# A change to a kernel

A Trainium2 kernel in raw Bass. Each change is traced through the code before it is run; then its result is given, and at the end why.

## The inputs

From the reference program:

~~~python
kernel_name = 'mk_conv_attn_hybrid_d2_conv_nchw256_r4_4fe627'
~~~

The reference program's inputs, by name, type and shape:

~~~text
x: float32 [4, 64, 16, 16]
L0_conv_wq: float32 [8, 64]
L0_conv_bq: float32 [8]
L0_conv_wk: float32 [8, 64]
L0_conv_bk: float32 [8]
L0_conv_wv: float32 [8, 64]
L0_conv_bv: float32 [8]
L0_conv_wo: float32 [64, 8]
L0_conv_bo: float32 [64]
L1_attn_Wcq: float32 [64, 24]
L1_attn_q_norm_w: float32 [24]
L1_attn_Wq_nope: float32 [24, 512]
L1_attn_Wq_rope: float32 [24, 256]
L1_attn_Wckv: float32 [64, 32]
L1_attn_kv_norm_w: float32 [32]
L1_attn_Wk_nope: float32 [32, 512]
L1_attn_Wv: float32 [32, 512]
L1_attn_Wk_rope: float32 [64, 16]
L1_attn_W_imp: float32 [64, 1]
L1_attn_Wsel_k: float32 [64, 768]
L1_attn_Wsel_v: float32 [64, 512]
L1_attn_Wwin_k: float32 [64, 768]
L1_attn_Wwin_v: float32 [64, 512]
L1_attn_Wgate: float32 [64, 3]
L1_attn_Wproj: float32 [512, 64]
L1_ffn_U_i: float32 [64, 64]
L1_ffn_V_i: float32 [64, 64]
L1_ffn_b_i: float32 [64]
L1_ffn_U_f: float32 [64, 64]
L1_ffn_V_f: float32 [64, 64]
L1_ffn_b_f: float32 [64]
L1_ffn_U_c: float32 [64, 64]
L1_ffn_V_c: float32 [64, 64]
L1_ffn_b_c: float32 [64]
L1_ffn_U_o: float32 [64, 64]
L1_ffn_V_o: float32 [64, 64]
L1_ffn_b_o: float32 [64]
~~~

## The kernel

This version passes the check below. Parts that the changes do not touch are left out, as marked.

~~~python
from contextlib import ExitStack
import concourse.bass as bass
from concourse import mybir
F32 = mybir.dt.float32
BF16 = mybir.dt.bfloat16
ALU = mybir.AluOpType
ACT = mybir.ActivationFunctionType
AX = mybir.AxisListType
NB, CH, T = 4, 64, 256
INNER = 8
NH, NOPE, ROPE, VD = 16, 32, 16, 32
HD = NOPE + ROPE
RQ, RKV = 24, 32
WINDOW, KEEP = 32, 128
NP = NH // 2
TB = T // 128
MAXROW, ROPEROW = 32, 48
NGRP = NH // 4
# ... lines 19 to 22 left out
PLACED = {"wqa": (QROW, KROW), "wqb": (QROW, KROW), "wk1": (KROW, 128), "wwa": (0, KROW), "wwb": (0, KROW),
          "wsa": (0, KROW), "wsb": (0, KROW), "wkr": (0, KROW), "wv1": (KROW, 128), "wwv": (0, CH), "wsv": (0, CH)}
FIRST = ("pair", "ident", "wqk", "bqk", "wv2", "wo9", "bv9")
AWAKE = 3
STEPS = 8
def conv_attn_lstm(nc, d, out):
    with ExitStack() as ctx:
        def sb(name, shape, dt=F32):
            return ctx.enter_context(nc.sbuf_tensor(name, shape, dt))
        def sem(name):
            return ctx.enter_context(nc.semaphore(name))
        c = {k: sb("w_" + k, [128 if k in PLACED else d[k].shape[0], *d[k].shape[1:]]) for k in d if k != "x"}
# ... lines 35 to 41 stand in the diff
        v_half = sb("v_half", [128, 3, CH])
        xc = sb("xc", [128, 2, T])
        yc = sb("yc", [128, 2, T])
        qc, kc = sb("qc", [CH, 2, T]), sb("kc", [CH, 2, T])
        bnc = sb("bnc", [128, 2, 6])
# ... lines 47 to 75 left out
        gate = sb("gate", [128, NB, 3])
        diag = sb("diag", [128, NB * TB, 128])
        eqs = cpt[:, :, :, :].rearrange("p a k n -> p a (k n)")
        rank = sb("rank", [128, NB * TB])
        sel = sb("sel", [128, NB, TB])
# ... lines 81 to 92 stand in the diff
        VS = sb("VS", [128, NH, VD + 1])
        ra, rb = sb("ra", [128, 3, T]), sb("rb", [128, 3, T])
        nm = sb("nm", [128, NH, 4])
        cm = sb("cm", [32, NH])
        mx = sb("mx", [128, NP, 128])
        et = sb("et", [128, 3, 512])
        etc = sb("etc", [128, NH, 32])
# ... lines 100 to 102 left out
        oT = sb("oT", [128, NGRP, 128])
        xn2T = sb("xn2T", [CH + 1, T + STEPS, NB])
        x2T = diag[0:CH, :, :].rearrange("p (b t) n -> p b (t n)", b=NB)
        y = cp[0:CH, 0:NB, :]
        hh = sb("hh", [128, 2 * STEPS, NB])
        hs = sb("hs", [CH, 2, STEPS, NB])
        half = sb("half", [CH, STEPS, NB])
# ... lines 110 to 116 stand in the diff
        S = {n: sem(n) for n in names}
        block = ctx.enter_context(nc.Block())
        later = [k for k in c if k not in FIRST]
        nf, nw = len(FIRST), len(later)
        D = {}
        A_ = {"exp": 0, "cpt1": 9, "cpt3": 10, "gate": 11}
        E_BANK, P_BANK = (6, 7, 0, 1), (2, 3, 4, 5)
        def projections(qb):
            q, keys = slice(128 * qb, 128 * qb + 128), slice(0, 128 * qb + 128)
            w = lambda k, p, n: [c[k][:, i, :] for i in range(p, p + n)]
# ... lines 127 to 133 stand in the diff
                                  slice(0, KEEP)))
                if p % n1 == 0:
                    units.append(("plain", K1[:, p:p + n1, keys], w("wk1", p, n1), [], tok_b[:, keys], keys))
            return units
        def value_units(qb):
            x = tok_b[:, 128 * qb:128 * qb + 128]
            return [(V1[:, qb], x, c["wv1"]), (VW[:, qb], x, c["wwv"]), (VS[:, :, :], xs_b[:, :], c["wsv"])]
        UNITS, VALUES = [projections(qb) for qb in range(TB)], [value_units(qb) for qb in range(TB)]
        ND = [len(u) for u in UNITS]
        NR = [sum(k != "plain" for k, *_ in u) for u in UNITS]
# ... lines 144 to 149 stand in the diff
        P_SLOTS, M_SLOTS = 7, 8
        E_SLOT = P_SLOTS + M_SLOTS
        MT_SLOTS, EC_SLOTS = (E_SLOT - 2, E_SLOT + 1), (E_SLOT - 1, E_SLOT + 3)
        def unit_slot(qb, n):
            return n * P_SLOTS // ND[qb]
# ... lines 155 to 161 stand in the diff
            return b * per_batch[qb] + qb * NB * per_batch[0]
        def same(qb, b, n):
            return before(qb, b, (n, n))
        def turned(qb, b):
            return same(qb, b, NGRP) + qb
        @block.sync
        def _(sp):
# ... lines 169 to 171 left out
            for k in FIRST:
# ... lines 173 to 180 left out
        def _(pool):
            made = [0]
            def const(ins):
                made[0] += 1
                ins.then_inc(S["pool_c"], 1)
                pool.wait_ge(S["pool_c"], made[0])
            const(nc.gpsimd.memset(idle16[:, :], 0.0))
            const(nc.gpsimd.memset(oT[:, :, :], 0.0))
            const(nc.gpsimd.memset(x1_all[:, 0:TB, :], 0.0))
            nc.gpsimd.memset(osum[:, :, :, :], 0.0).then_inc(S["oc_ready"], 1)
            pool.wait_ge(S["oc_ready"], 1)
            for k, (r0, r1) in PLACED.items():
                t = krw if k == "wkr" else c[k]
                if r0 > 0:
                    const(nc.gpsimd.memset(t[0:r0], 0.0))
                if r1 < 128:
                    const(nc.gpsimd.memset(t[r1:128], 0.0))
            const(nc.gpsimd.memset(tok[:, :, ONEROW:KROW], 1.0))
# ... lines 199 to 206 stand in the diff
            const(nc.gpsimd.memset(hh[:, :, :], 0.0))
            const(nc.gpsimd.memset(scan[:, :], 0.0))
            const(nc.gpsimd.memset(xn2T[0:CH, T:T + STEPS, :], 0.0))
            const(nc.gpsimd.memset(half[:, :, :], 0.5))
            nc.gpsimd.memset(hs[:, 0, :, :], 0.0).then_inc(S["hs_ready"], 1)
            nc.gpsimd.memset(hs[:, 1, :, :], 0.0).then_inc(S["hs_ready"], 1)
            const(nc.gpsimd.memset(scan[:, 1:13:3], 1.0))
            const(nc.gpsimd.memset(scan[:, 17:29:3], 1.0))
            D["const"] = made[0]
            def stage(b):
# ... lines 217 to 223 stand in the diff
                    cols = len(wa) * (at.stop - at.start)
# ... lines 225 to 243 stand in the diff
                    outputs(b, 0)
                stage(b + 1)
                if outputs:
                    outputs(b, 1)
                for n in range(NGRP):
                    pool.wait_ge(S["o_free"], same(qb, b, NGRP) + n + 1)
                    pool.wait_ge(S["ot_ready"], turned(qb, b) + max(n, 1))
                    part = [oprod[:, n % 2, 4 * j:4 * j + 4, :].rearrange("p h v -> p (h v)") for j in range(3)]
                    nc.gpsimd.tensor_tensor(osum[:, n % 2, 0, :], part[0], part[1], ALU.add).then_inc(S["pool"], 1)
                    pool.wait_ge(S["pool"], same(qb, b, NGRP) + n + 1)
                    nc.gpsimd.tensor_tensor(osum[:, n % 2, 1, :], osum[:, n % 2, 0, :], part[2],
                                            ALU.add).then_inc(S["oc_ready"], 1)
                    if outputs and n == 1:
                        outputs(b, 2)
            def chunk_outputs(k, u):
# ... lines 259 to 263 left out
                nc.gpsimd.tensor_tensor(y[:, :, cols], x2T[:, :, cols],
                                        hs[:, u % 2, :, :].rearrange("p t b -> p b t"),
                                        ALU.add).then_inc(S["y_done"], 1)
            pool.wait_ge(S["tok_ready"], 1)
            nc.gpsimd.tensor_copy(tok_b[:, :], tokT[:, 0, :]).then_inc(S["staged"], 1)
            const(nc.gpsimd.tensor_copy(tokT[:, NB, :], tokT[:, 0, :]))
            pool.wait_ge(S["xs_ready"], 1)
            nc.gpsimd.tensor_copy(xs_b[:, :], xsT[:, 0, :]).then_inc(S["staged"], 1)
            const(nc.gpsimd.tensor_copy(xsT[:, NB, :], xsT[:, 0, :]))
# ... lines 273 to 275 left out
            with pool.Fori(0, NB) as b:
                attention(b, 1, lambda b, u: chunk_outputs(b * (SLOTS // STEPS), u))
                chunk_outputs(b * (SLOTS // STEPS), 3)
# ... lines 279 to 283 left out
        def _(dve):
            count = [0]
            def inc(ins):
                ins.then_inc(S["dve"], 1)
                count[0] += 1
                return count[0]
# ... lines 290 to 306 left out
            for j in range(2):
                n = inc(v.bn_aggr(mvc[:, j, :], bnc[:, j, :]))
            after(n)
            inc(v.tensor_copy(gsum[:, 0:2], mvc[:, :, 0]))
            link(v.tensor_tensor(gtmp[:, :], mvc[:, :, 0], mvc[:, :, 0], ALU.mult))
            D["gsum"] = inc(v.tensor_tensor(gsum[:, 2:4], mvc[:, :, 1], gtmp[:, :], ALU.add))
            dve.wait_ge(S["w_first"], 16 * nf)
            inc(v.tensor_copy(ident16[:, :], ident[:, :]))
# ... lines 315 to 318 left out
            link(v.tensor_scalar(gtmp[:, :], gtmp[:, :], 1e-5, None, ALU.add))
            rsqrt(grstd[:, :], gtmp[:, :], 2)
            for j in range(2):
                D["yc"] = inc(v.tensor_scalar(yc[:, j, :], xc[:, j, :], grp[:, j:j + 1], grstd[:, j:j + 1],
                                              ALU.subtract, ALU.mult))
            dve.wait_ge(S["pe"], PE["wvo"])
            D["wvo"] = inc(v.tensor_copy(wvo[:, :], bank[2][:, 0:CH]))
            dve.wait_ge(S["pe"], PE["qk"])
            inc(v.tensor_scalar(qc[:, :, :], bank[0][0:CH, :].rearrange("p (j n) -> p j n", j=2), c["bqk"][:, 0:1],
                                None, ALU.add))
            D["qk"] = inc(v.tensor_scalar(kc[:, :, :], bank[1][0:CH, :].rearrange("p (j n) -> p j n", j=2),
                                          c["bqk"][:, 1:2], None, ALU.add))
            dve.wait_ge(S["pe"], PE["vw"])
            for h in range(2):
                inc(v.tensor_copy(vw[:, :, :].rearrange("p (j h k) n -> p j h k n", j=2, h=2)[:, :, h],
                                  bank[3 + h][:, 0:4 * CH].rearrange("p (j k n) -> p j k n", j=2, n=CH)))
            link(v.tensor_copy(cst[:, :], bank[6][:, 0:CH]))
            for j in range(2):
                for t in range(TB):
                    src = bank[5][:, 256 * j + 128 * t:256 * j + 128 * t + 128].rearrange("p (h c) -> p h c", h=2)
                    D["xtok"] = inc(v.tensor_tensor(
                        x1[:, 4 * j + t:4 * j + t + 3:2, :], src,
                        cst[:, :].unsqueeze(1).broadcast_to([128, 2, CH]), ALU.add))
            for e in range(4):
                dve.wait_ge(S["pe"], PE[f"energy{e}"])
                src = bank[E_BANK[e]][:, :].rearrange("p (a n) -> p a n", a=2)
                D[f"cmax{e}"] = inc(v.tensor_reduce(cmax[:, 2 * e:2 * e + 2], src, AX.X, ALU.max, negate=True))
            for e in range(2):
                dve.wait_ge(S["pe"], PE[f"ptr{2 * e}"])
                D[f"cpt{2 * e}"] = inc(v.tensor_copy(
                    cpt[:, 4 * e:4 * e + 2, :, :],
# ... lines 350 to 355 stand in the diff
            inc(v.tensor_scalar(v_half[:, 1:3, :], c["v3"][:, 1:3, :], 0.25, None, ALU.mult))
            inc(v.tensor_scalar(v_half[:, 0, :], c["v3"][:, 0, :], 0.5, None, ALU.mult))
            inc(v.tensor_copy(krw[CH:KROW, :, :], c["wkr"][CH:KROW, :, :]))
            inc(v.tensor_scalar(krw[0:CH, :, :], c["wkr"][0:CH, :, :], 1.0 / NH, None, ALU.mult))
# ... lines 360 to 364 left out
            link(v.tensor_tensor(x1[:, :, :], x1[:, :, :], tmp[:, :, :], ALU.add))
            def layer_norm(dst, src, first, every):
                blocks = list(range(first, NB * TB, every))
                for i, a in enumerate(blocks):
                    n = inc(v.bn_stats(bn[:, i, :], src[:, a, :]))
                after(n)
                for i in range(len(blocks)):
                    n = inc(v.bn_aggr(mv[:, i, :], bn[:, i, :]))
                after(n)
                m = len(blocks)
                link(v.tensor_scalar(vare[:, 0:m], mv[:, 0:m, 1], 1e-5, None, ALU.add))
                rsqrt(rstd[:, 0:m], vare[:, 0:m], m)
                for i, a in enumerate(blocks):
                    n = inc(v.tensor_scalar(dst[:, a, :], src[:, a, :], mv[:, i, 0:1], rstd[:, i:i + 1],
# ... lines 379 to 381 left out
            for e in range(2):
                dve.wait_ge(S["pe"], PE[f"xnT{e}"])
                D["xnT"] = inc(v.tensor_copy(tokT[0:CH, 2 * e:2 * e + 2, :],
# ... lines 385 to 389 left out
            inc(v.tensor_reduce(ssq[:, 0, :], sq[:, :, 0:RQ], AX.X, ALU.add))
            link(v.tensor_reduce(ssq[:, 1, :], sq[:, :, RQ:IMP], AX.X, ALU.add))
            inc(v.tensor_scalar(ssq[:, 0, :], ssq[:, 0, :], 1.0 / RQ, 1e-6, ALU.mult, ALU.add))
            link(v.tensor_scalar(ssq[:, 1, :], ssq[:, 1, :], 1.0 / RKV, 1e-6, ALU.mult, ALU.add))
            rsqrt(rms[:, :, :].rearrange("p k a -> p (k a)"), ssq[:, :, :].rearrange("p k a -> p (k a)"), 16)
            inc(v.tensor_tensor(tok[:, :, QROW:ONEROW], cat[:, :, CQ:CKV],
                                rms[:, 0, :].unsqueeze(2).broadcast_to([128, 8, RQ]), ALU.mult))
            D["cqn"] = inc(v.tensor_tensor(tok[:, :, KROW:128], cat[:, :, CKV:IMP],
# ... lines 398 to 427 left out
            link(v.tensor_reduce(gm1[:, :], gate[:, :, :], AX.X, ALU.add))
# ... lines 429 to 433 left out
            for a in range(8):
                D["psel"] = inc(v.tensor_scalar(diag[:, a, :], c["iota"][:, :], pos[:, a % 2, a // 2:a // 2 + 1],
                                                sel[:, a // 2, a % 2:a % 2 + 1], ALU.is_equal, ALU.mult))
            dve.wait_ge(S["pe"], PE["selT"])
            dve.wait_ge(S["pool_c"], D["const"])
# ... lines 439 to 441 left out
            def residual(b, qb):
                dve.wait_ge(S["y_ready"], same(qb, b, 1) + qb + 1)
                v.tensor_tensor(x2_all[:, TB * b + qb, :], x1_all[:, TB * b + qb, :], bank[AUX][:, 0:CH],
                                ALU.add).then_inc(S["x2_done"], 1)
            def attention(b, qb, steps):
                nseg = 3 + qb
                u = 0
                def rotate(n):
                    nonlocal u
                    kind, dst, wa, _, x, at = UNITS[qb][n]
                    g, w = len(wa), at.stop - at.start
                    src = unit_bank(qb, n)
                    dve.wait_ge(S["pjd_ready"], before(qb, b, ND) + n + 1)
                    if kind == "plain":
                        dve.wait_ge(S["rp_done"], before(qb, b, NR) + 1)
                        v.tensor_tensor(dst, src[:, :].rearrange("p (g n) -> p g n", g=g),
                                        krp[:, at].unsqueeze(1).broadcast_to([128, g, w]),
                                        ALU.add).then_inc(S["pjd_free"], 1)
                        return
                    if u >= 3:
                        dve.wait_ge(S["rp_done"], before(qb, b, NR) + u - 2)
                    A, B, a_, b_ = (t.rearrange("p (g n) -> p g n", g=g) for t in (
                        src[:, 0:g * w], src[:, T:T + g * w], ra[:, u % 3, 0:g * w], rb[:, u % 3, 0:g * w]))
                    C, R = (t[:, at].unsqueeze(1).broadcast_to([128, g, w]) for t in (c["cos"], c["sin"]))
                    v.tensor_tensor(a_, A, C, ALU.mult)
                    v.tensor_tensor(b_, B, R, ALU.mult).then_inc(S["pjd_free"], 1)
# ... lines 468 to 474 stand in the diff
                    half_nm = nm[:, 8 * e:8 * e + 8, :]
                    if qb == 1:
                        if e == 0:
                            dve.wait_ge(S["cn_ready"], b + 1)
                            v.tensor_reduce(cm[:, :], bank[AUX][0:32, :].rearrange("p (h n) -> p h n", n=32), AX.X,
                                            ALU.max).then_inc(S["cn_free"], 1)
                        v.tensor_tensor(half_nm[:, :, 1], half_nm[:, :, 0], half_nm[:, :, 1],
                                        ALU.max).then_inc(S["cn_free"], 1)
                        if e == 0:
                            dve.wait_ge(S["cn_free"], b * 5 + 1)
                        v.tensor_tensor(half_nm[0:32, :, 3], half_nm[0:32, :, 3], cm[:, 8 * e:8 * e + 8],
                                        ALU.max).then_inc(S["cn_free"], 1)
                        dve.wait_ge(S["cn_free"], b * 5 + 3 + 2 * e)
                    v.tensor_scalar(mx[:, 4 * e:4 * e + 4, :].rearrange("p g (f r) -> p (g f) r", f=2)[
                        :, :, MAXROW:MAXROW + 3], half_nm[:, :, nseg - 3:nseg], -1.0, None,
# ... lines 490 to 496 stand in the diff
                    dve.wait_ge(S["pv_done"], same(qb, b, NH) + 4 * n + 4)
                    O = bank[OUT + n % 2][:, 0:12 * (VD + 1)].rearrange("p (a n) -> p a n", n=VD + 1)
                    v.reciprocal(orec[:, n % 2, :], O[:, :, VD]).then_inc(S["dve"], 1)
                    dve.wait_ge(S["dve"], D["attn"][qb] + b * 2 * NGRP + 2 * n + 1)
                    v.tensor_tensor(ow[:, n % 2, :].rearrange("p (j h) -> p j h", j=3),
                                    orec[:, n % 2, :].rearrange("p (j h) -> p j h", j=3),
                                    gate[:, b, :].unsqueeze(2).broadcast_to([128, 3, 4]),
                                    ALU.mult).then_inc(S["dve"], 1)
                    dve.wait_ge(S["dve"], D["attn"][qb] + b * 2 * NGRP + 2 * n + 2)
                    if n >= 2:
                        dve.wait_ge(S["oc_ready"], same(qb, b, NGRP) + n)
                    v.tensor_tensor(oprod[:, n % 2, :, :], O[:, :, 0:VD],
                                    ow[:, n % 2, :].unsqueeze(2).broadcast_to([128, 12, VD]),
                                    ALU.mult).then_inc(S["o_free"], 1)
                def slot(t):
                    if t == 2:
                        residual(b, qb)
                    for n in range(ND[qb]):
                        if unit_slot(qb, n) == t:
                            rotate(n)
                    for h in range(NH):
                        if max_slot(h) == t:
                            maxima(h)
                            if h % 8 == 7:
# ... lines 521 to 528 stand in the diff
                    if t > 0:
                        slot(t - 1)
                    if steps:
                        steps[1](b * SLOTS, t)
                slot(SLOTS - 1)
            def tail(qb):
                residual(NB, qb)
                dve.wait_ge(S["x2_done"], (NB + 1) * (qb + 1))
                D["xn2"].append(layer_norm(xn, x2, qb, TB))
                cols = slice(128 * qb, 128 * qb + 128)
# ... lines 539 to 547 left out
            def step_end(t, s):
# ... lines 549 to 551 left out
                v.tensor_tensor_scan(bank[CELL][0:CH, 0:12], scan[:, 0:12], scan[:, 16:28], 0.0, ALU.mult,
                                     ALU.add).then_inc(S["c_new"], 1)
# ... lines 554 to 556 left out
                v.scalar_tensor_tensor(out=hh[0:CH, slot, :], in0=scan[:, 30:42:3], scalar=1.0,
                                       in1=bank[CELL][0:CH, 16:20], op0=ALU.add, op1=ALU.mult).then_inc(S["h_ready"], 1)
# ... lines 559 to 561 left out
            count[0] += NB * 2 * NGRP
            tail(0)
            D["attn"].append(count[0])
            dve.wait_ge(S["pool_c"], D["const"])
            v.memset(bank[CELL][0:CH, 0:12], 0.0).then_inc(S["h_ready"], 1)
            with dve.Fori(0, NB) as b:
                chunk = lambda t: b * (SLOTS // STEPS)
                attention(b, 1, (step_start, step_end))
            count[0] += NB * 2 * NGRP
# ... lines 571 to 575 left out
                    step_start(k * STEPS, s)
                    step_end(k * STEPS, s)
        @block.scalar
        def _(act):
            a_ = nc.scalar
            for k in later:
                r0, r1 = PLACED.get(k, (0, d[k].shape[0]))
                act.dma_start(c[k][r0:r1], d[k][...]).then_inc(S["w_ready"], 16)
            for e in range(4):
                act.wait_ge(S["dve"], D[f"cmax{e}"])
                for i in range(2):
                    a = 2 * e + i
                    a_.activation(cp[:, a, :], bank[E_BANK[e]][:, 256 * i:256 * i + 256], ACT.Exp,
                                  bias=cmax[:, a:a + 1], accum_out=csum[:, a:a + 1]).then_inc(S["act"], 1)
            for e in range(2):
                act.wait_ge(S["pe"], PE[f"ptr{2 * e + 1}"])
                a_.activation(cpt[:, 4 * e + 2:4 * e + 4, :, :],
# ... lines 593 to 595 left out
            a_.activation(gate[:, :, :], gsm[:, :, :], ACT.Exp, scale=1.0 / T).then_inc(S["act"], 1)
            def ot_copy(b, qb, g):
                act.wait_ge(S["ot_ready"], turned(qb, b) + g + 2)
                a_.activation(oT[:, g % NGRP, :], bank[AUX][:, 0:128], ACT.Copy).then_inc(S["ot_done"], 1)
            def attention(b, qb, step):
                def keep():
                    act.wait_ge(S["rp_done"], before(qb, b, NR) + NR[qb])
                    a_.activation(ks_kept[:, b, :, :], KS[:, :, :], ACT.Copy).then_inc(S["kept"], 1)
# ... lines 604 to 612 stand in the diff
                def values(m):
                    act.wait_ge(S["pja_ready"], before(qb, b, NV) + m + 1)
                    if qb == 0 and m < 2:
                        r, kept = ((0, v1_kept), (128 - WINDOW, vw_kept))[m]
                        a_.activation(kept[:, b], bank[AUX][r:, :].rearrange("p (h v) -> p h v", v=VD),
                                      ACT.Copy).then_inc(S["kept"], 1)
                    a_.activation(VALUES[qb][m][0][:, :, 0:VD], bank[AUX][:, :].rearrange("p (h v) -> p h v", v=VD),
# ... lines 620 to 626 stand in the diff
                    cols = 128 * (3 + qb)
                    act.wait_ge(S["st_ready"], same(qb, b, NH) + h + 1)
                    if h >= 3:
                        act.wait_ge(S["pv_done"], same(qb, b, NH) + h - 2)
                    a_.activation(et[:, h % 3, 0:cols], bank[(h + 1) % RING][:, 0:cols], ACT.Exp,
                                  scale=SCALE).then_inc(S["ex_done"], 1)
                def corner(e):
                    act.wait_ge(S["ec_ready"], b * 2 + e + 1)
                    a_.activation(etc[96:128, 8 * e:8 * e + 8, :],
                                  bank[AUX][96:128, 0:256].rearrange("p (h n) -> p h n", n=32),
                                  ACT.Exp, scale=SCALE).then_inc(S["ec_done"], 1)
                for t in range(SLOTS):
                    if step:
                        step(b * SLOTS, t)
                    if t == 1:
                        ot_copy(b, qb, -1)
                    if 0 <= t - FIRST_VALUES < NV[qb]:
                        values(t - FIRST_VALUES)
# ... lines 645 to 652 left out
                    if E_SLOT <= t < E_SLOT + NH:
                        exponentials(t - E_SLOT)
                    for g in range(NGRP - 1):
                        if out_slot(g) == t:
                            ot_copy(b, qb, g)
            def gates(src, n):
                dst = scan[:, 2:2 + 14 * n].rearrange("p (g x) -> p g x", g=n)[:, :, 0:12:3]
                a_.activation(dst, src.rearrange("p (g b) -> p g b", g=n), ACT.Tanh).then_inc(S["t_gate"], 1)
# ... lines 661 to 664 left out
            def step_alone(t, s, outputs_before):
# ... lines 666 to 668 left out
                a_.activation(scan[:, 30:42:3], bank[2 + s // STEPS][0:CH, 4 * (s % STEPS):4 * (s % STEPS) + 4], ACT.Tanh)
# ... lines 670 to 690 left out
        def _(pe):
            mm, tr = nc.tensor.matmul, nc.tensor.transpose
            def part(out, lhsT, rhs, start):
                return mm(out, lhsT, rhs, start=start, stop=True, skip_group_check=True)
# ... lines 695 to 704 left out
            pe.wait_ge(S["w_first"], 16 * nf)
# ... lines 706 to 716 left out
            for a in range(8):
                b, kb = a // 2, a % 2
# ... lines 719 to 747 left out
            def token_transposes(src, rows, banks, names, sem_done):
                for e in range(2):
                    for i in range(4):
                        n = tr(bank[banks[e]][0:rows, 128 * i:128 * i + 128], src[:, 4 * e + i, :], ident[:, :])
                    if sem_done is None:
# ... lines 753 to 760 left out
            pe.wait_ge(S["w_ready"], 16 * nw)
# ... lines 762 to 767 left out
            pe.wait_ge(S["pool_c"], D["const"])
# ... lines 769 to 773 left out
            for a in range(8):
                n = part(bank[a // 4][:, 128 * (a % 4):128 * (a % 4) + 128], ones[:, :], diag[:, a, :], a % 4 == 0)
# ... lines 776 to 778 left out
            part(bank[2][:, 0:NB], c["lt"][:, :], sel[:, :, 0], True)
            part(bank[2][:, NB:2 * NB], c["lt"][:, :], sel[:, :, 1], False)
            done("pos", part(bank[2][:, NB:2 * NB], ones[:, :], sel[:, :, 0], False))
            keep_awake(8, bank[6])
            pe.wait_ge(S["dve"], D["psel"])
            for a in range(8):
                n = part(bank[3][0:CH, KEEP * (a // 2):KEEP * (a // 2) + KEEP], xn[:, a, :], diag[:, a, :], a == 0)
            done("selT", n)
            def out_t(b, qb, g):
                pe.wait_ge(S["oc_ready"], same(qb, b, NGRP) + g + 2)
                if g >= 1:
                    pe.wait_ge(S["ot_done"], turned(qb, b) + g + 1)
                elif g == 0 and qb == 0:
                    pe.wait_ge(S["mta_done"], same(qb, b, 2) + 2)
                tr(bank[AUX][:, 0:128], osum[:, g % 2, 1, :], ident[:, :]).then_inc(S["ot_ready"], 1)
            def project_out(b, qb):
                pe.wait_ge(S["ot_done"], turned(qb, b) + 1)
                for g in range(NGRP):
                    last = mm(bank[AUX][:, 0:CH], oT[:, g, :], c["wproj"][:, g, :], start=g == 0, stop=g == NGRP - 1)
                last.then_inc(S["y_ready"], 1)
            def attention(b, qb, step):
                q, nk = slice(128 * qb, 128 * qb + 128), 128 * (qb + 1)
                def project(n):
                    kind, _, wa, wb, x, at = UNITS[qb][n]
                    o, w = unit_bank(qb, n), at.stop - at.start
                    if n >= RING:
                        pe.wait_ge(S["pjd_free"], before(qb, b, ND) + n - RING + 1)
                    for i in range(len(wa)):
                        last = part(o[:, w * i:w * i + w], wa[i], x, i == 0)
                    for i in range(len(wb)):
                        last = part(o[:, T + w * i:T + w * i + w], wb[i], x, False)
                    last.then_inc(S["pjd_ready"], 1)
                def values_in(m):
                    if m == 0:
                        pe.wait_ge(S["x2_done"], same(qb, b, 1) + qb + 1)
                    else:
# ... lines 815 to 841 stand in the diff
                    pe.wait_ge(S["mx_ready"], same(qb, b, 2) + e + 1)
                    if e == 0:
                        pe.wait_ge(S["pja_free"], before(qb, b, NV) + NV[qb])
                    elif qb == 0:
                        pe.wait_ge(S["mta_done"], same(qb, b, 2) + 1)
                    else:
                        pe.wait_ge(S["ec_done"], b * 2 + 1)
# ... lines 849 to 873 stand in the diff
                    g = h // 4
                    pe.wait_ge(S["ex_done"], same(qb, b, NH) + h + 1)
                    if h % 8 == 0 and qb == 1:
# ... lines 877 to 882 stand in the diff
                    for kb in range(qb + 1):
                        part(o[0], e[kb], V1[:, kb, h, :], kb == 0)
                    part(o[1], e[qb + 1], VS[:, h, :], True)
                    last = part(o[2], e[qb + 2], VW[:, qb, h, :], True)
                    if qb == 1:
                        last = part(o[2][0:32, :], etc[96:128, h, :], VW[96:128, 0, h, :], False)
                    last.then_inc(S["pv_done"], 1)
                pe.wait_ge(S["staged"], same(qb, b, 2) + 2)
                for t in range(SLOTS):
                    if step:
                        step(b * SLOTS, t)
                    for n in range(ND[qb]):
                        if unit_slot(qb, n) == t:
                            project(n)
                    if t == 1:
                        out_t(b, qb, -1)
                    if t == 2:
# ... lines 900 to 918 stand in the diff
                pe.wait_ge(S["ot_done"], turned(qb, b) + NGRP)
            def tail(qb):
                out_t(NB, qb, -1)
                project_out(NB, qb)
                pe.wait_ge(S["x2_done"], (NB + 1) * (qb + 1))
                for i, src in enumerate((x2, xn)):
# ... lines 925 to 927 left out
                    for b in range(NB):
                        n = tr(bank[1 - i][0:CH, 128 * b:128 * b + 128], src[:, TB * b + qb, :], ident[:, :])
                    n.then_inc(S["tail"], 1)
                pe.wait_ge(S["tail_done"], 2 * qb + 2)
            def gate_inputs(o, first, gates):
                n = len(gates)
                for i, g in enumerate(gates):
                    part(o[0:CH, 0:4 * n * STEPS].rearrange("p (t g b) -> p t g b", g=n, b=NB)[:, :, i, :],
                         u_half[:, g, :], xn2T[:, bass.ds(first, STEPS), :], i == 0)
            def state_part(o, s, gates):
                for i, g in enumerate(gates):
                    at = 4 * (len(gates) * (s % STEPS) + i)
                    last = part(o[0:CH, at:at + 4], v_half[:, g, :], hh[:, (s - 1) % (2 * STEPS), :], False)
                return last
# ... lines 942 to 999 left out
    for n, src, one in (("ww", "Wwin_k", 2), ("ws", "Wsel_k", 1)):
# ... lines 1001 to 1042 left out
~~~

## The check

Each version is built for the chip and then run in the instruction-level simulator with its race detector on. The run must end, and the outputs must be finite and agree with the reference within bounds. A version can fail by a data race, a semaphore race, a deadlock, NaN or inf, wrong values, a read of memory that it has not written, or a refusal by the build. The simulator fills memory that was never written with NaN and refuses most reads of bytes that still belong to an earlier tile.

## Change 1, to the kernel above

~~~diff
--- before.py
+++ after.py
@@ -35,7 +35,9 @@
         ident, ones = c["ident"], c["ones"]
         idle16 = sb("idle16", [128, 512], BF16)
         ident16 = sb("ident16", [128, 128], BF16)
+        swap16 = sb("swap16", [128, 128], BF16)
         masks16 = sb("masks16", [128, 4, 128], BF16)
+        swapped16 = sb("swapped16", [128, 4, 128], BF16)
         corner16 = sb("corner16", [128, 2, 32], BF16)
         krw = sb("krw", [128, 2, 128])
         u_half = sb("u_half", [CH + 1, 3, CH])
@@ -81,12 +83,13 @@
         pos = sb("pos", [128, TB, NB])
         xsT = sb("xsT", [128, NB + 1, KEEP])
         tok_b, xs_b = sb("tok_b", [128, T]), sb("xs_b", [128, KEEP])
-        QT = sb("QT", [128, NP, 2, T])
+        QT = sb("QT", [128, NP, T])
         K1, KW = (sb(n, [128, NP, T]) for n in ("K1", "KW"))
         KS = sb("KS", [128, NP, KEEP])
         krp = sb("krp", [128, T])
         ks_kept = sb("ks_kept", [128, NB, NP, KEEP])
-        kw_kept = sb("kw_kept", [128, NB, NP, WINDOW])
+        kw_kept = sb("kw_kept", [128, NB, NP, 2, WINDOW])
+        kw_pad = sb("kw_pad", [128, NP, 2, WINDOW])
         v1_kept = cpt[:, :, :, :].rearrange("p a k n -> p (a k n)").rearrange("p (b h v) -> p b h v", b=NB, h=NH)
         vw_kept = cp[128 - WINDOW:, :, :].rearrange("p a n -> p (a n)").rearrange("p (b h v) -> p b h v", b=NB, h=NH)
         V1, VW = (sb(n, [128, TB, NH, VD + 1]) for n in ("V1", "VW"))
@@ -110,7 +113,7 @@
         scan = sb("scan", [CH, 56])
         bank = [ctx.enter_context(nc.psum_tensor(f"bank{i}", [128, 512], F32)) for i in range(8)]
         names = """w_first w_ready x_ready dve act pe pool pool_c staged pjd_ready pjd_free pja_ready pja_free rp_done
-            sm_ready sm_free cn_ready cn_free mx_ready mt_ready mtv_done mta_done x2_done q_low
+            sm_ready sm_free cn_ready cn_free mx_ready mt_ready mtv_done mta_done x2_done kw_half
             hs_ready st_ready ex_done ec_ready ec_done pv_done o_free oc_ready ot_ready ot_done
             y_ready kept restored tok_ready xs_ready h_ready g_in o_in t_gate c_new t_cell hc_ready
             y_done out_done tail tail_done""".split()
@@ -127,7 +130,7 @@
             units = [("rope", krp[:, keys].unsqueeze(1), [krw[:, 0, :]], [krw[:, 1, :]], tok_b[:, keys], keys)]
             n1 = 512 // keys.stop
             for p in range(0, NP, 2):
-                units.append(("query", QT[:, p:p + 2, :, q], w("wqa", p, 2), w("wqb", p, 2), tok_b[:, q], q))
+                units.append(("query", QT[:, p:p + 2, q], w("wqa", p, 2), w("wqb", p, 2), tok_b[:, q], q))
                 units.append(("rope", KW[:, p:p + 2, q], w("wwa", p, 2), w("wwb", p, 2), tok_b[:, q], q))
                 if qb == 0:
                     units.append(("rope", KS[:, p:p + 2, :], w("wsa", p, 2), w("wsb", p, 2), xs_b[:, :],
@@ -144,6 +147,11 @@
         NV = [len(u) for u in VALUES]
         NG = [(n - 1) // NGRP for n in NR]
         RING, AUX, OUT, CELL, GATES = 3, 3, 4, 6, 7
+        S_BANKS = (0, 1, 2, 4, 5)
+        def score_bank(h):
+            return bank[S_BANKS[h % 5]]
+        def free_after(k):
+            return max(h for h in range(NH) if S_BANKS[h % 5] == k) + 1
         def unit_bank(qb, n):
             return bank[(n - ND[qb]) % RING]
         SLOTS = T // TB // NB
@@ -155,7 +163,9 @@
         def max_slot(h):
             return P_SLOTS + h * M_SLOTS // NH
         def out_slot(g):
-            return E_SLOT + 4 * g + 6
+            return E_SLOT + 4 * g + 7
+        def out_values(n):
+            return min(E_SLOT + 4 * n + 5, SLOTS - 1)
         FIRST_VALUES = 3
         RESTORE_SLOTS = (0, 1, 2, 6)
         def before(qb, b, per_batch):
@@ -199,8 +209,8 @@
             const(nc.gpsimd.memset(xsT[CH:128, :, :], 1.0))
             const(nc.gpsimd.memset(xn2T[CH:CH + 1, :, :], 1.0))
             const(nc.gpsimd.memset(mx[:, :, :], 0.0))
-            const(nc.gpsimd.memset(QT[64:128, :, 0, :], 0.0))
-            const(nc.gpsimd.memset(QT[0:64, :, 1, :], 0.0))
+            const(nc.gpsimd.memset(kw_kept[64:128, :, :, 0, :], 0.0))
+            const(nc.gpsimd.memset(kw_kept[0:64, :, :, 1, :], 0.0))
             const(nc.gpsimd.memset(V1[:, :, :, VD:VD + 1], 1.0))
             const(nc.gpsimd.memset(VW[:, :, :, VD:VD + 1], 1.0))
             const(nc.gpsimd.memset(VS[:, :, VD:VD + 1], 1.0))
@@ -217,7 +227,7 @@
                 nc.gpsimd.tensor_copy(tok_b[:, :], tokT[:, b, :]).then_inc(S["staged"], 1)
                 nc.gpsimd.tensor_copy(xs_b[:, :], xsT[:, b, :]).then_inc(S["staged"], 1)
             def attention(b, qb, outputs=None):
-                u = q = 0
+                u = 0
                 for n, (kind, dst, wa, _, x, at) in enumerate(UNITS[qb]):
                     if kind == "plain":
                         continue
@@ -225,19 +235,13 @@
                     pool.wait_ge(S["pjd_free"], before(qb, b, ND) + n + 1)
                     src = [t[:, u % 3, 0:cols].rearrange("p (g n) -> p g n", g=len(wa)) for t in (ra, rb)]
                     u += 1
-                    if kind == "query":
-                        q += 1
-                        nc.gpsimd.tensor_tensor(dst[0:64, :, 0, :], src[0][0:64], src[1][0:64],
-                                                ALU.add).then_inc(S["q_low"], 1)
-                        pool.wait_ge(S["q_low"], same(qb, b, NGRP) + q)
-                        nc.gpsimd.tensor_tensor(dst[64:128, :, 1, :], src[0][64:128], src[1][64:128],
-                                                ALU.add).then_inc(S["rp_done"], 1)
-                        pool.wait_ge(S["rp_done"], before(qb, b, NR) + u)
-                    else:
-                        nc.gpsimd.tensor_tensor(dst, src[0], src[1], ALU.add).then_inc(S["rp_done"], 1)
+                    nc.gpsimd.tensor_tensor(dst, src[0], src[1], ALU.add).then_inc(S["rp_done"], 1)
                 if qb == 0:
                     pool.wait_ge(S["rp_done"], before(qb, b, NR) + NR[qb])
-                    nc.gpsimd.tensor_copy(kw_kept[:, b, :, :], KW[:, :, 128 - WINDOW:128]).then_inc(S["kept"], 1)
+                    for i in range(2):
+                        r = slice(64 * i, 64 * i + 64)
+                        nc.gpsimd.tensor_copy(kw_kept[r, b, :, i, :], KW[r, :, 128 - WINDOW:128]).then_inc(S["kw_half"], 1)
+                        pool.wait_ge(S["kw_half"], 2 * b + i + 1)
                 pool.wait_ge(S["pja_ready"], before(qb, b, NV) + NV[qb])
                 pool.wait_ge(S["pjd_ready"], before(qb, b, ND) + ND[qb])
                 if outputs:
@@ -350,6 +354,10 @@
                     bank[P_BANK[2 * e]][:, :].rearrange("p (a k n) -> p a k n", a=2, k=2)))
             dve.wait_ge(S["w_ready"], 16 * nw)
             inc(v.tensor_copy(masks16[:, :, :], c["masks"][:, :, :]))
+            for i in range(2):
+                here, there = slice(64 * i, 64 * i + 64), slice(64 - 64 * i, 128 - 64 * i)
+                inc(v.tensor_copy(swapped16[here, :, :], c["masks"][there, :, :]))
+                inc(v.tensor_copy(swap16[here, :], ident[there, :]))
             inc(v.tensor_copy(corner16[:, :, :], c["corner"][:, :, :]))
             inc(v.tensor_scalar(u_half[:, 1:3, :], c["u3"][:, 1:3, :], 0.5, None, ALU.mult))
             inc(v.tensor_copy(u_half[:, 0, :], c["u3"][:, 0, :]))
@@ -468,7 +476,7 @@
                     u += 1
                 def maxima(h):
                     dve.wait_ge(S["sm_ready"], same(qb, b, NH) + h + 1)
-                    v.tensor_reduce(nm[:, h, 0:nseg], bank[h % RING][:, 0:128 * nseg].rearrange(
+                    v.tensor_reduce(nm[:, h, 0:nseg], score_bank(h)[:, 0:128 * nseg].rearrange(
                         "p (s n) -> p s n", s=nseg), AX.X, ALU.max).then_inc(S["sm_free"], 1)
                 def minus_max(e):
                     dve.wait_ge(S["sm_free"], same(qb, b, NH) + 8 * e + 8)
@@ -490,7 +498,7 @@
                         ALU.mult).then_inc(S["mx_ready"], 1)
                 def max_rows(e):
                     dve.wait_ge(S["mt_ready"], same(qb, b, 2) + e + 1)
-                    v.tensor_copy(QT[MAXROW:MAXROW + 3, 4 * e:4 * e + 4, 0, 128 * qb:128 * qb + 128],
+                    v.tensor_copy(QT[MAXROW:MAXROW + 3, 4 * e:4 * e + 4, 128 * qb:128 * qb + 128],
                                   bank[AUX][MAXROW:MAXROW + 3, :].rearrange("p (g n) -> p g n", g=4)
                                   ).then_inc(S["mtv_done"], 1)
                 def outputs(n):
@@ -521,8 +529,9 @@
                                 minus_max(h // 8)
                     if t in MT_SLOTS:
                         max_rows(MT_SLOTS.index(t))
-                    if t >= E_SLOT + 4 and (t - E_SLOT) % 4 == 0:
-                        outputs((t - E_SLOT) // 4 - 1)
+                    for n in range(NGRP):
+                        if out_values(n) == t:
+                            outputs(n)
                 for t in range(SLOTS):
                     if steps:
                         steps[0](b * SLOTS, t)
@@ -604,9 +613,10 @@
                 def restore(t):
                     if t == 0:
                         act.wait_ge(S["pjd_ready"], before(qb, b, ND) + 1)
-                        act.wait_ge(S["kept"], NB * 4)
+                        act.wait_ge(S["kept"], NB * 3)
+                        act.wait_ge(S["kw_half"], NB * 2)
                     dst, src = ((KS[:, :, :], ks_kept[:, b, :, :]),
-                                (KW[:, :, 128 - WINDOW:128], kw_kept[:, b, :, :]),
+                                (kw_pad[:, :, :, :], kw_kept[:, b, :, :, :]),
                                 (V1[:, 0, :, 0:VD], v1_kept[:, b]),
                                 (VW[128 - WINDOW:, 0, :, 0:VD], vw_kept[:, b]))[RESTORE_SLOTS.index(t)]
                     a_.activation(dst, src, ACT.Copy).then_inc(S["restored"], 1)
@@ -620,7 +630,7 @@
                                   ACT.Copy).then_inc(S["pja_free"], 1)
                 def max_rows(e):
                     act.wait_ge(S["mtv_done"], same(qb, b, 2) + e + 1)
-                    a_.activation(QT[64 + MAXROW:64 + MAXROW + 3, 4 * e:4 * e + 4, 1, 128 * qb:128 * qb + 128],
+                    a_.activation(QT[64 + MAXROW:64 + MAXROW + 3, 4 * e:4 * e + 4, 128 * qb:128 * qb + 128],
                                   bank[AUX][64 + MAXROW:64 + MAXROW + 3, :].rearrange("p (g n) -> p g n", g=4),
                                   ACT.Copy).then_inc(S["mta_done"], 1)
                 def exponentials(h):
@@ -815,27 +825,40 @@
                         pe.wait_ge(S["pja_free"], before(qb, b, NV) + m)
                     _, x, w = VALUES[qb][m]
                     mm(bank[AUX][:, :], x, w[:, :], start=True, stop=True).then_inc(S["pja_ready"], 1)
-                def scores(h):
-                    Q, p, o = QT[:, h // 2, h % 2, q], h // 2, bank[h % RING]
-                    if h % 4 == 0:
-                        pe.wait_ge(S["rp_done"], before(qb, b, NR) + 1 + NG[qb] * (h // 4 + 1))
-                    if h == 0 and qb == 1:
+                def masked(h, out, mask, sem_last):
+                    r = slice(64 * (h % 2), 64 * (h % 2) + 64)
+                    part(out, ident16[r, :], masks16[r, mask, :], False)
+                    last = part(out, swap16[r, :], swapped16[r, mask, :], False)
+                    if sem_last:
+                        last.then_inc(S[sem_last], 1)
+                def scores(p):
+                    pair = (2 * p, 2 * p + 1)
+                    if p % 2 == 0:
+                        pe.wait_ge(S["rp_done"], before(qb, b, NR) + 1 + NG[qb] * (p // 2 + 1))
+                    if p == 0 and qb == 1:
                         pe.wait_ge(S["restored"], b * 4 + 4)
-                    if h < RING:
-                        pe.wait_ge(S["pjd_free"], before(qb, b, ND) + ND[qb] - RING + 1 + h)
-                    else:
-                        pe.wait_ge(S["sm_free"], same(qb, b, NH) + h - RING + 1)
-                    part(o[:, 0:nk], Q, K1[:, p, 0:nk], True)
-                    part(o[:, nk:nk + 128], Q, KS[:, p, :], False)
-                    part(o[:, nk + 128:nk + 256], Q, KW[:, p, q], False)
-                    part(o[:, nk - 128:nk], ident16[:, :], masks16[:, 0, :], False)
-                    part(o[:, nk + 128:nk + 256], ident16[:, :], masks16[:, 2, :], False).then_inc(S["sm_ready"], 1)
+                    if p == 0:
+                        pe.wait_ge(S["pjd_free"], before(qb, b, ND) + ND[qb] - RING + 2)
+                    elif p == 1:
+                        pe.wait_ge(S["pjd_free"], before(qb, b, ND) + ND[qb])
+                        pe.wait_ge(S["o_free"], same(qb, b, NGRP))
+                    if p >= 2:
+                        pe.wait_ge(S["sm_free"], same(qb, b, NH) + 2 * p + 1 - 4)
+                    for key, o_at in ((K1, slice(0, nk)), (KS, slice(nk, nk + 128)), (KW, slice(nk + 128, nk + 256))):
+                        at = slice(0, nk) if key is K1 else slice(0, 128) if key is KS else q
+                        for h in pair:
+                            r = slice(64 * (h % 2), 64 * (h % 2) + 64)
+                            part(score_bank(h)[:, o_at], QT[r, p, q], key[r, p, at], key is K1)
+                    for h in pair:
+                        masked(h, score_bank(h)[:, nk - 128:nk], 0, None)
+                    for h in pair:
+                        masked(h, score_bank(h)[:, nk + 128:nk + 256], 2, "sm_ready")
                 def corner():
                     pe.wait_ge(S["pja_free"], before(qb, b, NV) + NV[qb])
                     pe.wait_ge(S["rp_done"], before(qb, b, NR) + NR[qb])
                     for h in range(NH):
                         o = bank[AUX][0:32, 32 * h:32 * h + 32]
-                        part(o, QT[:, h // 2, h % 2, 128:160], KW[:, h // 2, 96:128], h == 0)
+                        part(o, QT[:, h // 2, 128:160], kw_pad[:, h // 2, h % 2, :], h == 0)
                     part(bank[AUX][0:32, :].rearrange("p (h n) -> p h n", n=32), ident16[0:32, 0:32],
                          corner16[0:32, 0:1, :].broadcast_to([32, NH, 32]), False).then_inc(S["cn_ready"], 1)
                 def max_transposes(e):
@@ -849,25 +872,28 @@
                     for p in range(4):
                         last = tr(bank[AUX][:, 128 * p:128 * p + 128], mx[:, 4 * e + p, :], ident[:, :])
                     last.then_inc(S["mt_ready"], 1)
-                def scores_t(h):
-                    Q, p, o = QT[:, h // 2, h % 2, q], h // 2, bank[(h + 1) % RING]
-                    if h % 8 == 0:
-                        pe.wait_ge(S["mta_done"], same(qb, b, 2) + h // 8 + 1)
-                    if h < RING:
-                        pe.wait_ge(S["sm_free"], same(qb, b, NH) + NH - RING + 1 + h)
-                    else:
-                        pe.wait_ge(S["ex_done"], same(qb, b, NH) + h - RING + 1)
-                    for kb in range(qb + 1):
-                        part(o[:, 128 * kb:128 * kb + 128], K1[:, p, 128 * kb:128 * kb + 128], Q, kb == 0)
-                    part(o[:, nk:nk + 128], KS[:, p, :], Q, False)
-                    part(o[:, nk + 128:nk + 256], KW[:, p, q], Q, False)
-                    part(o[:, nk - 128:nk], ident16[:, :], masks16[:, 1, :], False)
-                    part(o[:, nk + 128:nk + 256], ident16[:, :], masks16[:, 3, :], False).then_inc(S["st_ready"], 1)
+                def scores_t(p):
+                    pair = (2 * p, 2 * p + 1)
+                    if p % 4 == 0:
+                        pe.wait_ge(S["mta_done"], same(qb, b, 2) + p // 4 + 1)
+                    if p < 2:
+                        pe.wait_ge(S["sm_free"], same(qb, b, NH) + max(free_after((h + 1) % RING) for h in pair))
+                    if p >= 1:
+                        pe.wait_ge(S["ex_done"], same(qb, b, NH) + 2 * p + 1 - RING + 1)
+                    blocks = [(K1, slice(128 * kb, 128 * kb + 128), 128 * kb) for kb in range(qb + 1)]
+                    for key, at, o_at in blocks + [(KS, slice(0, 128), nk), (KW, q, nk + 128)]:
+                        for h in pair:
+                            r = slice(64 * (h % 2), 64 * (h % 2) + 64)
+                            part(bank[(h + 1) % RING][:, o_at:o_at + 128], key[r, p, at], QT[r, p, q], o_at == 0)
+                    for h in pair:
+                        masked(h, bank[(h + 1) % RING][:, nk - 128:nk], 1, None)
+                    for h in pair:
+                        masked(h, bank[(h + 1) % RING][:, nk + 128:nk + 256], 3, "st_ready")
                 def corner_t(e):
                     pe.wait_ge(S["mta_done"], same(qb, b, 2) + e + 1)
                     for h in range(8 * e, 8 * e + 8):
                         o = bank[AUX][96:128, 32 * (h % 8):32 * (h % 8) + 32]
-                        part(o, KW[:, h // 2, 96:128], QT[:, h // 2, h % 2, 128:160], h % 8 == 0)
+                        part(o, kw_pad[:, h // 2, h % 2, :], QT[:, h // 2, 128:160], h % 8 == 0)
                     part(bank[AUX][96:128, 0:256].rearrange("p (h n) -> p h n", n=32), ident16[96:128, 96:128],
                          corner16[96:128, 1:2, :].broadcast_to([32, 8, 32]), False).then_inc(S["ec_ready"], 1)
                 def values(h):
@@ -877,6 +903,8 @@
                         pe.wait_ge(S["ec_done"], b * 2 + h // 8 + 1)
                     if h % 4 == 0 and g >= 2:
                         pe.wait_ge(S["o_free"], same(qb, b, NGRP) + g - 1)
+                    elif h % 4 == 0:
+                        pe.wait_ge(S["sm_free"], same(qb, b, NH) + NH)
                     o = [bank[OUT + g % 2][:, (4 * j + h % 4) * (VD + 1):(4 * j + h % 4 + 1) * (VD + 1)]
                          for j in range(3)]
                     e = [et[:, h % 3, 128 * i:128 * i + 128] for i in range(4)]
@@ -900,19 +928,21 @@
                         project_out(b, qb)
                     if 0 <= t - FIRST_VALUES < NV[qb]:
                         values_in(t - FIRST_VALUES)
-                    for h in range(NH):
-                        if max_slot(h) == t:
-                            scores(h)
+                    for p in range(NP):
+                        if max_slot(2 * p) == t:
+                            scores(p)
                     if t == P_SLOTS + 2 and qb == 1:
                         corner()
                     if t in MT_SLOTS:
                         max_transposes(MT_SLOTS.index(t))
                     if t in EC_SLOTS and qb == 1:
                         corner_t(EC_SLOTS.index(t))
-                    if E_SLOT <= t < E_SLOT + NH:
-                        scores_t(t - E_SLOT)
-                    if E_SLOT < t <= E_SLOT + NH:
-                        values(t - E_SLOT - 1)
+                    if E_SLOT <= t < E_SLOT + NH and (t - E_SLOT) % 2 == 0:
+                        scores_t((t - E_SLOT) // 2)
+                    if E_SLOT + 2 <= t:
+                        values(t - E_SLOT - 2)
+                    if t == E_SLOT + NH:
+                        values(NH - 1)
                     for g in range(NGRP - 1):
                         if out_slot(g) == t:
                             out_t(b, qb, g)
~~~

### Trace

1. Hunks in order.
- New bf16 `swap16`, `swapped16`.
- `QT` loses its half axis; `kw_kept` gains one; `kw_pad` is new.
- Semaphore `q_low` becomes `kw_half`.
- The query unit's `dst` becomes `QT[:, p:p + 2, q]`.
- `S_BANKS`, `score_bank`, `free_after` are new: scores over banks 0, 1, 2, 4, 5.
- `out_slot` moves to +7; `out_values` is new.
- Pool zeroes halves of `kw_kept` instead of `QT`; the query add is one instruction; the `kw_kept` copy is two.
- DVE builds the swapped tiles; `maxima`, `max_rows`, `outputs` change index or slot.
- ACT: `kept` target NB*3, new `kw_half` wait, restore into `kw_pad`, `max_rows` index.
- PE: scores by pairs on 64 rows, masks in two parts, corners from `kw_pad`, a new `sm_free` wait in `values`, new slots.

2. Space per partition: `QT` −8192 bytes, `kw_kept` +4096, `kw_pad` +2048, `swap16` +256, `swapped16` +1024. The net is −768, so space closes.

3. Do split masks give the full mask? For an even head, `ident16[0:64]` sends mask rows 0..63 to output rows 0..63. `swap16[0:64]` holds `ident[64:128]`, so row k has its one at column k+64, and `swapped16[0:64]` holds mask rows 64..127. Together all 128 output rows get their mask once. The odd head is the mirror. The four DVE copies have one SBUF input each and start at partition 0 or 64. They follow `dve.wait_ge(S["w_ready"], 16 * nw)`; `ident` is in FIRST. PE later waits for `D["psel"]`, a later DVE count, before any score.

4. Pair scores. Head 2p reads rows 0:64 of `QT` and the key, head 2p+1 rows 64:128. Formerly the other half of Q was zero, so the product is the same. The key list is K1 with start true, then KS and KW with start false. By the Trainium skill's PSUM page, the start clears bits over the whole bank; the later parts overwrite fresh columns, and the masks add. Each head has its own bank, so one start cannot clear its partner.

5. Can two row tiles meet in one bank, which that page forbids? Within a pair the banks differ: p=0 has 0,1; p=1 has 2,4; p=2 has 5,0. All matmuls of one head, masks included, use its own row half. Bank 0 passes from head 0 (low) to head 5 (high) behind `sm_free`: p=2 waits 2*2+1-4 = 1, exactly head 0's maximum. At p=7, head 15 reuses head 10's bank; the wait is 11, which is right. Head 14 reuses head 9's, covered too.

6. First use of the banks. Units end on banks 0, 1, 2 for n = ND-3, ND-2, ND-1. p=0 waits `pjd_free` ND-1, freeing 0 and 1; p=1 waits ND, freeing 2. Bank 4 at p=1 and 5 at p=2 follow `o_free >= same(qb, b, NGRP)`, which counts every earlier DVE read of the output banks. For the very first batch, ACT's `cpt` copy from bank 5 precedes its `gate` activation on the same queue; whether `psel` chains back to the gate lies in left-out lines, though `sel` and `gate` come before it in DVE code, and PE's `xn` and `diag` work also waits on DVE.

7. K readiness: qb=0 has NR = 13, NG = 3; qb=1 has NR = 9, NG = 2. Pairs 2g and 2g+1 need group g, and the wait at even p is 1+NG*(p//2+1). Plain K1 for pair 0 precedes the last unit; for qb=1 the last plain unit is n = ND-1, covered by p=1's full wait before pairs 6 and 7.

8. Transposed scores use banks (h+1)%3. `free_after` gives bank 0: heads 0,5,10,15, so 16; bank 1: 12; bank 2: 13. p=0 on banks 1,2 waits 13; p=1 on 0,1 waits 16. For p>=1 the wait is `ex_done` 2p-1: head 2p+1 reuses head 2p-2's bank, needing 2p-1. p=7 waits 13, for head 12. This closes the read-then-overwrite question.

9. Does pairing make a cycle with ACT's three `et` slots? SLOTS = 32, E_SLOT = 15. Slot 15 issues heads 0,1; slot 17 heads 2,3 then `values(0)`; slot 19 heads 4,5. `scores_t(p)` needs exp(2p-2), which needs `pv_done` 2p-4; PE has issued values through 2p-3 by then, giving 2p-2. Last: slot 29 issues heads 14,15; slot 31 runs `values(14)` and `values(15)`, and exp(15) needs `pv_done` 13, issued by slot 29. Sixteen values are produced; no cycle.

10. Output slots: DVE `outputs` at 20, 24, 28, 31; PE reaches values 3, 7, 11, 15 at exactly these slots. `out_t` follows at 22, 26, 30, and DVE's slot 20 runs in its iteration 21, before recurrent step 22 is needed. ACT at slot 22 needs exp(7): `st_ready` 8 came from PE slot 21 and `pv_done` 5 also. So the recurrence does not close a loop. AUX at slot 22 is preceded by `values(5)`, the same head as before the change (21-16 = 5), hence the same `ex_done` point.

11. `values` in banks 4,5: h=0 and 4 wait `sm_free` 16, so every maximum has left those banks; g>=2 keeps the `o_free` wait.

12. Window copies. Pool zeroes `kw_kept[64:128,…,0]` and `kw_kept[0:64,…,1]`, then writes the complementary halves. `kw_half` reaches 2b+1, 2b+2, in total 8; ACT waits 8. `kept` now gets one from `keep` and two from `values` per batch: 12 = NB*3. ACT fills all of `kw_pad`; PE waits `restored` b*4+4 before scores and so before `corner`. Overwriting it next batch follows `pjd_ready` of the new batch, which PE issues after the last `corner_t`.

13. Corners multiply full 128-row `QT` by a `kw_pad` half with zeros opposite, so only the head's own rows count. `QT` is wholly written by the one Pool add, so no NaN meets a zero. Rows 32..34 and 96..98 get their maxima from DVE, then ACT; `mta_done` implies both before `scores_t` or `corner_t`. `corner` at slot 9 precedes any `max_rows`, and pair 7's scores at slot 14 read pairs outside e=0.

14. Removed Pool waits: the `q_low` wait ordered two halves of one query, now one instruction. `rp_done` still rises once per rotated unit; the copy still waits for all NR before reading KW, which matters for Pool core skew.

15. No fault followed from the printed lines. The riskiest access is scores taking banks 4 and 5, closed by `o_free` at p=1 and by `sm_free` NH in `values`. The left-out lines could hold another use of `kept`, `q_low` or these banks, which leaves a small doubt. The forecast is a pass.

Verdict before the run: it passes the check (chance of passing: 82 in 100).

### Result

The version passed the check. It also gave the right result on a Trainium2 chip.

## Why change 1 passed

A near version was refused by the build:

~~~text
AssertionError: ran out of SBUF while allocating tensor scan (dt.float32[64, 56]); need 224B, have 96B (base=229248, top=229344)
  line 1072, in kernel: conv_attn_lstm(nc, d, out)
  line 115, in conv_attn_lstm: scan = sb("scan", [CH, 56])
  line 31, in sb: return ctx.enter_context(nc.sbuf_tensor(name, shape, dt))
~~~

From that version to this one (the hunks that bear on the fault; 5 others are left out):

~~~diff
--- before.py
+++ after.py
@@ -39,6 +39,4 @@
         masks16 = sb("masks16", [128, 4, 128], BF16)
         swapped16 = sb("swapped16", [128, 4, 128], BF16)
-        ident_s = sb("ident_s", [128, 128])
-        masks_s = sb("masks_s", [128, 4, 128])
         corner16 = sb("corner16", [128, 2, 32], BF16)
         krw = sb("krw", [128, 2, 128])
@@ -116,5 +114,5 @@
         bank = [ctx.enter_context(nc.psum_tensor(f"bank{i}", [128, 512], F32)) for i in range(8)]
         names = """w_first w_ready x_ready dve act pe pool pool_c staged pjd_ready pjd_free pja_ready pja_free rp_done
-            sm_ready sm_free cn_ready cn_free mx_ready mt_ready mtv_done mta_done x2_done q_low
+            sm_ready sm_free cn_ready cn_free mx_ready mt_ready mtv_done mta_done x2_done kw_half
             hs_ready st_ready ex_done ec_ready ec_done pv_done o_free oc_ready ot_ready ot_done
             y_ready kept restored tok_ready xs_ready h_ready g_in o_in t_gate c_new t_cell hc_ready
~~~

The tightest place is SBUF space. The message puts the top at 229344 and finds `scan` at base 229248, with 96 of its 224 bytes available: 128 short.

The near version also allocated `ident_s` and `masks_s`. These hold 128 and 4*128 fp32 values per partition, 512 + 2048 = 2560 bytes; the lines that fill and read them are not printed. In this version DVE makes the swap itself: `swapped16[here, :, :], c["masks"][there, :, :]` and `swap16[here, :], ident[there, :]`. It allocates neither `ident_s` nor `masks_s`. `scan` then starts at 226688 and ends at 226912, which leaves 2432 bytes.

Against the kernel before the change, `QT` gives back 8192 bytes. `kw_kept` takes 4096 more, `kw_pad` 2048, `swap16` 256 and `swapped16` 1024, a net of −768. With those two tiles the net would be +1792, while the earlier kernel had 1664 bytes left: the same 128 short.

The limit is stated by the message; the sizes come from the code. The near version also names the semaphore `q_low` where this version names `kw_half`, but its build stopped at the allocation, so the effect of that difference is not run.

The trace in hindsight. The forecast was right. Step 2 decided it: its net of −768 bytes recounts correctly, and the near version's message confirms that space was the narrow margin, though step 15 named banks 4 and 5 as the riskiest access. Steps 6 and 10 rested partly on left-out lines: the order of the ACT read of bank 5 against the first scores, and the slot of ACT's corner work on AUX. The pass shows that the check found no fault there, and that no hidden use of `q_low` broke the build. The correct chip result is reported separately for this version.

To carry over. When a change adds SBUF tiles to a nearly full kernel, add up bytes per partition for every tile added, grown or shrunk, staging tiles included, and compare the net with the space left.
